# A change to a kernel

A Trainium2 kernel in raw Bass. Each change is traced through the code before it is run; then its result is given, and at the end why.

## The inputs

The reference program's inputs, by name, type and shape:

~~~text
x: float32 [4, 512, 256]
cond_512: float32 [4, 128]
L0_cond_down_project: float32 [256, 64]
L0_cond_down_gamma: float32 [128, 64]
L0_cond_down_beta: float32 [128, 64]
L0_cond_up_project: float32 [64, 256]
L0_cond_up_gamma: float32 [128, 256]
L0_cond_up_beta: float32 [128, 256]
L1_cond_weight: float32 [256, 256]
L1_cond_bias: float32 [256]
L1_cond_affine_w: float32 [256, 128]
L1_cond_affine_b: float32 [256]
L2_cond_k_aff_w: float32 [256, 128]
L2_cond_k_aff_b: float32 [256]
L2_cond_k_w: float32 [256, 256]
L2_cond_k_b: float32 [256]
L2_cond_o_aff_w: float32 [256, 128]
L2_cond_o_aff_b: float32 [256]
L2_cond_o_w: float32 [256, 256]
L2_cond_o_b: float32 [256]
L3_cond_W_dec: float32 [128, 7710]
L3_cond_b_dec: float32 [7710]
L3_cond_V: float32 [30, 256]
~~~

## The kernel

This version passes the check below. Parts that the changes do not touch are left out, as marked.

~~~python
import numpy as np
import concourse.bass as bass
from concourse import mybir
B, S, D, C = 4, 512, 256, 128
HID = 64
NH, HD = 16, 16
RANK = 30
P = 128
NC_ = D // P
TILES = 2
TOK = S // TILES
U = 2
STRIP = 32
G = P // STRIP
PL = STRIP // 2
MOD = 3
CHUNK = 2 * D
NCH = RANK // 2
GAIN = float(1.0 / np.sqrt(C).astype(np.float32))
EPS = 1e-8
CLAMP = 256.0
PAR = {}
# ... lines 23 to 25 left out
    PAR[_n] = slice(_at, _at + _w)
    _at += _w
PARW = _at
CONSTW = 3 * P + U + B * P
def cond_resid_kernel(nc, xT, params, weights, kb, wdec, wdecb, bdec, vmat, consts, outT):
    f32 = mybir.dt.float32
    ALU = mybir.AluOpType
    ACT = mybir.ActivationFunctionType
    AX = mybir.AxisListType
    from contextlib import ExitStack
    ctx = ExitStack()
    with ctx:
        def sb(name, shape):
            return ctx.enter_context(nc.sbuf_tensor(name, shape, f32))
        def sem(name):
            return ctx.enter_context(nc.semaphore(name))
        par = sb("par", [P, PARW])
# ... lines 43 to 46 left out
        wdecb_sb = sb("wdecb_sb", [P, RANK])
        bdec_sb = sb("bdec_sb", [RANK, D + 1])
        v_sb = sb("v_sb", [RANK, D])
        con = sb("con", [P, CONSTW])
        x_sb = sb("x_sb", [P, B, NC_, S])
        cond_b = sb("cond_b", [P, B, P])
# ... lines 53 to 59 left out
        norm_k = sb("norm_k", [B, D])
        dem_k = sb("dem_k", [P, B, D])
# ... lines 62 to 66 left out
        gb_down = sb("gb_down", [P, B, 2, HID])
        gb_up = sb("gb_up", [HID, B, 2, D])
        urow = sb("urow", [P, 4, 2, D])
        u_sb = sb("u_sb", [RANK, B, D])
        ub_sb = sb("ub_sb", [RANK, B])
        bias3 = sb("bias3", [P, NC_, B])
        w_down = sb("w_down", [P, NC_, HID])
        w_up = sb("w_up", [HID, D])
        w_l1 = sb("w_l1", [P, NC_, D])
        w_k = sb("w_k", [P, NC_, D])
        w_o = sb("w_o", [P, NC_, D])
        w_3 = sb("w_3", [P, NC_, D])
        hid = sb("hid", [HID, S])
        x0 = sb("x0", [P, NC_, S])
        y1 = sb("y1", [P, NC_, S])
        x1 = sb("x1", [P, NC_, S])
        x1b = sb("x1b", [P, NC_, S])
        x2 = sb("x2", [P, NC_, S])
        att = sb("att", [P, NC_, S])
# ... lines 86 to 89 left out
        vT = [sb(f"vT{t}", [P, HD, STRIP]) for t in range(TILES)]
# ... lines 91 to 99 left out
        ot = [sb(f"ot{t}", [P, U, STRIP, NH]) for t in range(TILES)]
        urow_d = nc.dram_tensor("urow_d", [B, 4, G, 2, D], f32, kind="Internal").ap()
        ps_a = [ctx.enter_context(nc.psum_tensor(f"ps_a{i}", [P, 2, U * NH, PL], f32)) for i in range(2)]
        ps_p = ctx.enter_context(nc.psum_tensor("ps_p", [P, 2, S], f32))
        ps_q = ctx.enter_context(nc.psum_tensor("ps_q", [P, 2, S], f32))
        pick = [con[0:B, 3 * P + U + P * b:3 * P + U + P * b + P] for b in range(B)]
        flat_a = [a[:].rearrange("p b m l -> p b (m l)") for a in ps_a]
        ident = con[:, P:2 * P]
        half = [con[:, 3 * P + u:3 * P + u + 1] for u in range(U)]
        cond = par[:, PAR["cond"]]
        affb = par[:, PAR["affb"]]
        outb = par[:, PAR["outb"]]
        aff = par[:, PAR["aff"]].rearrange("p (l i) -> p l i", l=MOD)
        wd_raw = par[:, PAR["down"]].rearrange("p (c h) -> p c h", c=NC_)
        gbd_raw = par[:, PAR["gbdown"]]
        gbu_raw = par[:, PAR["gbup"]]
        wu_raw = par[0:HID, PAR["up"]]
        S_par_in = sem("par_in")
        S_w_in = sem("w_in")
        S_kb_in = sem("kb_in")
        S_con_in = sem("con_in")
        S_dec_in = sem("dec_in")
# ... lines 122 to 125 left out
        S_zeroed = sem("zeroed")
# ... lines 127 to 140 left out
        S_demo_rdy = sem("demo_rdy")
        S_normk_rdy = sem("normk_rdy")
        S_demk_ps = sem("demk_ps")
        S_demk_rdy = sem("demk_rdy")
        S_gbd_ps = sem("gbd_ps")
        S_gbd_rdy = sem("gbd_rdy")
        S_gbu_ps = sem("gbu_ps")
        S_gbu_rdy = sem("gbu_rdy")
        S_urow_ps = sem("urow_ps")
        S_urow_rdy = sem("urow_rdy")
        S_u_added = sem("u_added")
        S_ub_added = sem("ub_added")
        S_ub_ps = sem("ub_ps")
        S_b3_ps = sem("b3_ps")
        S_b3_rdy = sem("b3_rdy")
# ... lines 156 to 164 left out
        S_w3_rdy = sem("w3_rdy")
# ... lines 166 to 169 left out
        S_l1_ps = sem("l1_ps")
# ... lines 171 to 174 left out
        S_k_ps = sem("k_ps")
        S_kx_rdy = sem("kx_rdy")
# ... lines 177 to 179 left out
        S_s_ps = sem("s_ps")
        S_sc_rdy = sem("sc_rdy")
# ... lines 182 to 189 left out
        S_o_ps = sem("o_ps")
        S_ot_rdy = sem("ot_rdy")
        S_tr_ps = sem("tr_ps")
        S_att_rdy = sem("att_rdy")
        S_op_ps = sem("op_ps")
        S_x2_rdy = sem("x2_rdy")
        S_l3_ps = sem("l3_ps")
        S_res_rdy = sem("res_rdy")
        block = ctx.enter_context(nc.Block())
        @block.sync
        def _(sp):
            sp.dma_start(par[:], params).then_inc(S_par_in, 16)
            sp.dma_start(x_sb[:, 0], xT[:, 0]).then_inc(S_x_in, 16)
            sp.dma_start(wdec_sb[:], wdec).then_inc(S_dec_in, 16)
            sp.dma_start(wdecb_sb[:], wdecb).then_inc(S_dec_in, 16)
            sp.dma_start(bdec_sb[:], bdec).then_inc(S_dec_in, 16)
            sp.dma_start(v_sb[:], vmat).then_inc(S_dec_in, 16)
            for b in range(1, B):
                sp.wait_ge(S_x_in, 16 * b)
                sp.dma_start(x_sb[:, b], xT[:, b]).then_inc(S_x_in, 16)
            sp.wait_ge(S_urow_rdy, 4)
            for g in range(G):
                slots = 4 if 3 * G + g < NCH else 3
                sp.dma_start(urow_d[:, 0:slots, g], urow[STRIP * g:STRIP * g + B, 0:slots]).then_inc(S_ur_out, 16)
            sp.wait_ge(S_ur_out, 16 * G)
            sp.dma_start(u_sb[:], urow_d.rearrange("b n g k i -> (n g k) b i")[0:RANK]).then_inc(S_ur_in, 16)
            for b in range(B):
                sp.wait_ge(S_res_rdy, 2 * b + 2)
                sp.dma_start(outT[:, b], res[:]).then_inc(S_out_dma, 16)
            sp.wait_ge(S_out_dma, 16 * B)
        @block.gpsimd
        def _(pool):
            def weights_down_up(b):
                pool.wait_ge(S_gbd_rdy, b + 1)
                pool.wait_ge(S_down_ps, b)
                gd = gb_down[:, b, 0:1].to_broadcast([P, NC_, HID])
# ... lines 226 to 248 left out
            def weights_o(b):
                pool.wait_ge(S_op_ps, 2 * b)
                for c in range(NC_):
                    pool.tensor_scalar(w_o[:, c], w_raw[:, 2, c], style[:, 2, c, b:b + 1], 1.0,
                                       ALU.mult, ALU.mult).then_inc(S_wo_rdy, 1)
            def residual_bias(b):
                pool.wait_ge(S_x1_rdy, 2 * b + 2)
                pool.wait_ge(S_x2_rdy, 2 * b)
                for c in range(NC_):
                    pool.tensor_scalar(x1b[:, c], x1[:, c], 1.0, outb[:, NC_ + c:NC_ + c + 1],
                                       ALU.mult, ALU.add).then_inc(S_x1b_rdy, 1)
# ... lines 260 to 262 left out
            weights_l1_k(0)
            pool.wait_ge(S_dec_in, 64)
            residual_bias(0)
            pool.wait_ge(S_ur_in, 16)
            pool.tensor_tensor(u_sb[:], u_sb[:], bdec_sb[:, 0:D].rearrange("k (o i) -> k o i", o=1).to_broadcast([RANK, B, D]),
                               ALU.add).then_inc(S_u_added, 1)
            def batch(b, nxt):
                if nxt:
                    weights_down_up(b + 1)
                    weights_l1_k(b + 1)
                weights_o(b)
                if nxt:
                    residual_bias(b + 1)
# ... lines 276 to 278 left out
        def _(act):
            act.dma_start(con[:], consts).then_inc(S_con_in, 16)
            act.dma_start(w_raw[:], weights).then_inc(S_w_in, 16)
            act.dma_start(kb_b[:], kb.to_broadcast([P, D]).rearrange("p (h d) -> p h d", h=NH)).then_inc(S_kb_in, 16)
            act.wait_ge(S_w_in, 16)
            nc.scalar.activation(w_sq[:], w_raw[:], ACT.Square).then_inc(S_squares, 1)
            act.wait_ge(S_varo_in, 1)
            nc.scalar.activation(root_o[:], var_o[:], ACT.Sqrt).then_inc(S_rooto_rdy, 1)
            act.wait_ge(S_vark_in, 1)
            nc.scalar.activation(root_k[:], var_k[:], ACT.Sqrt).then_inc(S_rootk_rdy, 1)
            def gammas_up(b):
                act.wait_ge(S_gbu_ps, b + 1)
                nc.scalar.activation(gb_up[:, b].rearrange("h g i -> h (g i)"), flat_a[b % 2][0:HID, b // 2],
                                     ACT.Copy).then_inc(S_gbu_rdy, 1)
            def relu(b):
                act.wait_ge(S_down_ps, b + 1)
                act.wait_ge(S_up_ps, 2 * b)
                nc.scalar.activation(hid[:], ps_p[0:HID, 0], ACT.Relu).then_inc(S_hid_rdy, 1)
            def demodulate(b):
                act.wait_ge(S_demo_rdy, 1)
                for c in range(NC_):
                    act.wait_ge(S_l1_ps, 2 * b + c + 1)
                    act.wait_ge(S_x1_rdy, 2 * b)
                    nc.scalar.activation(y1[:, c], ps_q[:, c], ACT.Identity, bias=outb[:, c:c + 1],
                                         scale=dem_o[:, 0, c, b:b + 1]).then_inc(S_y_rdy, 1)
            def exponentials(b, t):
                act.wait_ge(S_sh_rdy, 2 * b + t + 1)
                act.wait_ge(S_pn_rdy, 2 * b + t)
                nc.scalar.activation(ex[:], sh[:], ACT.Exp, scale=HD ** -0.5).then_inc(S_ex_rdy, 1)
            def attention_copy(b):
                act.wait_ge(S_op_ps, 2 * b)
                for c in range(NC_):
                    act.wait_ge(S_tr_ps, 2 * b + c + 1)
                    nc.scalar.activation(att[:, c], ps_q[:, c], ACT.Copy).then_inc(S_att_rdy, 1)
            def result(b, c):
                act.wait_ge(S_b3_rdy, 1)
                act.wait_ge(S_out_dma, 16 * b)
                act.wait_ge(S_l3_ps, 2 * b + c + 1)
                nc.scalar.activation(res[:, c], ps_q[:, c], ACT.Identity,
                                     bias=bias3[:, c, b:b + 1]).then_inc(S_res_rdy, 1)
            gammas_up(0)
            relu(0)
            demodulate(0)
            for n in range(4):
                act.wait_ge(S_urow_ps, n + 1)
                nc.scalar.activation(urow[:, n].rearrange("p k i -> p (k i)"), flat_a[n % 2][:, n // 2],
                                     ACT.Copy).then_inc(S_urow_rdy, 1)
            for b in range(1, B):
                gammas_up(b)
            for b in range(B):
                nxt = b + 1 < B
                exponentials(b, 0)
                if nxt:
                    relu(b + 1)
                if b:
                    result(b - 1, 0)
                exponentials(b, 1)
                if b:
                    result(b - 1, 1)
                if nxt:
                    demodulate(b + 1)
                attention_copy(b)
            result(B - 1, 0)
            result(B - 1, 1)
        @block.vector
        def _(dve):
            v = nc.vector
            for a in ps_a:
                v.memset(a[:], 0.0).then_inc(S_zeroed, 1)
            v.memset(cond_z[:], 0.0).then_inc(S_zeroed, 1)
            dve.wait_ge(S_par_in, 16)
            v.tensor_copy(cond_b[:], cond.rearrange("p (b o) -> p b o", o=1).to_broadcast([P, B, P])).then_inc(S_cond_rep, 1)
            dve.wait_ge(S_style_ps, 1)
            for l in range(MOD):
                for c in range(NC_):
                    n = l * NC_ + c
                    v.tensor_scalar(style[:, l, c], ps_p[:, 1, B * n:B * n + B], GAIN if l == 0 else 1.0,
                                    affb[:, n:n + 1], ALU.mult, ALU.add).then_inc(S_styled, 1)
            dve.wait_ge(S_styled, 6)
            v.tensor_tensor(style_sq[:], style[:], style[:], ALU.mult).then_inc(S_style_sq, 1)
            def gammas_down(b):
                dve.wait_ge(S_gbd_ps, b + 1)
                v.tensor_copy(gb_down[:, b].rearrange("p g h -> p (g h)"), ps_q[:, 1, P * b:P * b + P]).then_inc(S_gbd_rdy, 1)
            gammas_down(0)
            dve.wait_ge(S_zeroed, 3)
            v.tensor_copy(cond_z[:, 0:B], cond).then_inc(S_cond_pad, 1)
            dve.wait_ge(S_varo_ps, 1)
            v.tensor_scalar(var_o[:].rearrange("p l c b -> p (l c b)"), ps_p[:, 1, 64:64 + 2 * NC_ * B], EPS, None,
                            ALU.add).then_inc(S_varo_in, 1)
            dve.wait_ge(S_vark_ps, 1)
            v.tensor_scalar(var_k[:], ps_q[0:B, 0, 0:D], EPS, None, ALU.add).then_inc(S_vark_in, 1)
            dve.wait_ge(S_rooto_rdy, 1)
            v.reciprocal(rec_o[:], root_o[:]).then_inc(S_demo_step, 1)
# ... lines 372 to 375 left out
            dve.wait_ge(S_demo_step, 3)
            v.tensor_scalar(corr_o[:], corr_o[:], -0.5, 1.5, ALU.mult, ALU.add).then_inc(S_demo_step, 1)
            dve.wait_ge(S_demo_step, 4)
            v.tensor_tensor(dem_o[:], rec_o[:], corr_o[:], ALU.mult).then_inc(S_demo_rdy, 1)
            dve.wait_ge(S_rootk_rdy, 1)
            v.reciprocal(rec_k[:], root_k[:]).then_inc(S_demk_step, 1)
# ... lines 382 to 385 left out
            dve.wait_ge(S_demk_step, 3)
            v.tensor_scalar(corr_k[:], corr_k[:], -0.5, 1.5, ALU.mult, ALU.add).then_inc(S_demk_step, 1)
            dve.wait_ge(S_demk_step, 4)
            v.tensor_tensor(norm_k[:], rec_k[:], corr_k[:], ALU.mult).then_inc(S_normk_rdy, 1)
            def demodulation_k(b):
                dve.wait_ge(S_demk_ps, b + 1)
                v.tensor_copy(dem_k[:, b], ps_q[:, b % 2, 0:D] if b == 0 else flat_a[0][:, 0, 0:D]).then_inc(S_demk_rdy, 1)
            def layer0_residual(b):
                dve.wait_ge(S_x_in, 16 * b + 16)
                dve.wait_ge(S_l1_ps, 2 * b)
                for c in range(NC_):
                    dve.wait_ge(S_up_ps, 2 * b + c + 1)
                    v.scalar_tensor_tensor(x0[:, c], x_sb[:, b, c], 2.0, ps_p[:, c], ALU.mult, ALU.add).then_inc(S_x0_rdy, 1)
            def layer1_residual(b):
                dve.wait_ge(S_k_ps, 2 * b)
                dve.wait_ge(S_x1b_rdy, 2 * b)
                for c in range(NC_):
                    dve.wait_ge(S_y_rdy, 2 * b + c + 1)
                    v.tensor_scalar(y1[:, c], y1[:, c], -CLAMP, CLAMP, ALU.max, ALU.min).then_inc(S_clipped, 1)
                for c in range(NC_):
                    dve.wait_ge(S_clipped, 2 * b + c + 1)
                    v.tensor_tensor(x1[:, c], x0[:, c], y1[:, c], ALU.add).then_inc(S_x1_rdy, 1)
            def keys(b, t):
                n = 2 * b + t
                dve.wait_ge(S_k_ps, n + 1)
                dve.wait_ge(S_kb_in, 16)
                v.tensor_tensor(kx[t][:], ps_p[:, t].rearrange("p (u h d) -> p u h d", u=U, h=NH),
                                kb_b[:].rearrange("p (o h) d -> p o h d", o=1).to_broadcast([P, U, NH, HD]), ALU.add).then_inc(S_kx_rdy, 1)
                dve.wait_ge(S_kx_rdy, n + 1)
                dve.wait_ge(S_s_ps, 2 * b)
                v.transpose(kT[t][:], kx[t][:].rearrange("p u h d -> p h u d")).then_inc(S_kT_rdy, 1)
                dve.wait_ge(S_kT_rdy, n + 1)
                for u in range(U):
                    v.tensor_scalar(kTz[t][:, u], kT[t][:], half[u], None, ALU.mult).then_inc(S_kTz_rdy, 1)
            def values(b, t):
                n = 2 * b + t
                dve.wait_ge(S_o_ps, 2 * b)
                v.transpose(vT[t][:], kx[t][:].rearrange("p u j d -> p d u j")).then_inc(S_vT_rdy, 1)
            def softmax_shift(b, t):
                n = 2 * b + t
                dve.wait_ge(S_s_ps, n + 1)
                v.transpose(sc[:], ps_a[t][:].rearrange("p b m l -> p m b l")).then_inc(S_sc_rdy, 1)
                dve.wait_ge(S_sc_rdy, n + 1)
                v.reduce_max(mx[:], sc[:, :, 0:NH], AX.X).then_inc(S_mx_rdy, 1)
                dve.wait_ge(S_mx_rdy, n + 1)
                v.tensor_tensor(sh[:], sc[:, :, 0:NH],
                                mx[:].rearrange("p (m o) -> p m o", o=1).to_broadcast([P, U * NH, NH]),
                                ALU.subtract).then_inc(S_sh_rdy, 1)
            def softmax_norm(b, t):
                n = 2 * b + t
                dve.wait_ge(S_ex_rdy, n + 1)
                v.reduce_sum(zs[:], ex[:], AX.X).then_inc(S_zs_rdy, 1)
                dve.wait_ge(S_zs_rdy, n + 1)
                v.reciprocal(rz[:], zs[:]).then_inc(S_rz_rdy, 1)
                dve.wait_ge(S_rz_rdy, n + 1)
                v.tensor_tensor(pn[:], ex[:], rz[:].rearrange("p (m o) -> p m o", o=1).to_broadcast([P, U * NH, NH]),
                                ALU.mult).then_inc(S_pn_rdy, 1)
                dve.wait_ge(S_pn_rdy, n + 1)
                v.transpose(pT[:], pn[:].rearrange("p (u h) j -> p h u j", u=U)).then_inc(S_pT_rdy, 1)
                dve.wait_ge(S_pT_rdy, n + 1)
                dve.wait_ge(S_o_ps, 2 * b)
                for u in range(U):
                    v.tensor_scalar(pTz[t][:, u], pT[:], half[u], None, ALU.mult).then_inc(S_pTz_rdy, 1)
            def attention_out(b, t):
                n = 2 * b + t
                dve.wait_ge(S_o_ps, n + 1)
                dve.wait_ge(S_tr_ps, 2 * b)
                v.transpose(ot[t][:].rearrange("p u d h -> p u h d"),
                            ps_a[1 - t][:].rearrange("p b m l -> p m b l")).then_inc(S_ot_rdy, 1)
            def layer3_weight(b):
                dve.wait_ge(S_l3_ps, 2 * b)
                dve.wait_ge(S_w3_ps, b + 1)
                for c in range(NC_):
                    eye = con[:, P * (1 - c):P * (1 - c) + D]
                    v.tensor_tensor(w_3[:, c], flat_a[1][:, 0, D * c:D * c + D], eye, ALU.add).then_inc(S_w3_rdy, 1)
            def layer2_residual(b):
                dve.wait_ge(S_x1b_rdy, 2 * b + 2)
                dve.wait_ge(S_l3_ps, 2 * b)
                for c in range(NC_):
                    dve.wait_ge(S_op_ps, 2 * b + c + 1)
                    v.scalar_tensor_tensor(x2[:, c], ps_p[:, c], dem_o[:, 1, c, b:b + 1], x1b[:, c],
                                           ALU.mult, ALU.add).then_inc(S_x2_rdy, 1)
            dve.wait_ge(S_con_in, 16)
            layer0_residual(0)
            demodulation_k(0)
            layer1_residual(0)
            keys(0, 0)
            keys(0, 1)
            dve.wait_ge(S_dec_in, 64)
            dve.wait_ge(S_ub_ps, 1)
            v.tensor_scalar(ub_sb[:], ps_q[0:RANK, 0, 0:B], bdec_sb[:, D:D + 1], None, ALU.add).then_inc(S_ub_added, 1)
            dve.wait_ge(S_b3_ps, 1)
            v.tensor_copy(bias3[:], ps_q[:, 0, 64:64 + NC_ * B].rearrange("p (c b) -> p c b", c=NC_)).then_inc(S_b3_rdy, 1)
            for b in range(1, B):
                gammas_down(b)
                demodulation_k(b)
            for b in range(B):
                nxt = b + 1 < B
                values(b, 0)
                values(b, 1)
                softmax_shift(b, 0)
                softmax_norm(b, 0)
                softmax_shift(b, 1)
                if nxt:
                    layer0_residual(b + 1)
                softmax_norm(b, 1)
                if nxt:
                    layer1_residual(b + 1)
                attention_out(b, 0)
                attention_out(b, 1)
                if nxt:
                    keys(b + 1, 0)
                    keys(b + 1, 1)
                layer3_weight(b)
                layer2_residual(b)
        @block.tensor
        def _(pe):
            mm = nc.tensor.matmul
            def gammas(b):
                pe.wait_ge(S_gbd_rdy, b)
                mm(ps_q[:, 1, P * b:P * b + P], cond_b[:, b], gbd_raw, start=True, stop=True).then_inc(S_gbd_ps, 1)
                mm(flat_a[b % 2][0:HID, b // 2], cond_b[:, b, 0:HID], gbu_raw, start=True, stop=True).then_inc(S_gbu_ps, 1)
            pe.wait_ge(S_par_in, 16)
            for l in range(MOD):
                for c in range(NC_):
                    n = l * NC_ + c
                    last = mm(ps_p[:, 1, B * n:B * n + B], aff[:, l, P * c:P * c + P], cond, start=True, stop=True)
            last.then_inc(S_style_ps, 1)
            pe.wait_ge(S_cond_rep, 1)
            pe.wait_ge(S_zeroed, 2)
            gammas(0)
            pe.wait_ge(S_squares, 1)
            pe.wait_ge(S_style_sq, 1)
            for i, l in enumerate((0, 2)):
                for h in range(NC_):
                    for c in range(NC_):
                        at = 64 + B * (NC_ * i + h)
                        last = mm(ps_p[:, 1, at:at + B], w_sq[:, l, c, P * h:P * h + P], style_sq[:, l, c],
                                  start=c == 0, stop=c == NC_ - 1)
            last.then_inc(S_varo_ps, 1)
            for c in range(NC_):
                last = mm(ps_q[0:B, 0, 0:D], style_sq[:, 1, c], w_sq[:, 1, c], start=c == 0, stop=c == NC_ - 1)
            last.then_inc(S_vark_ps, 1)
            def down(b):
                pe.wait_ge(S_x_in, 16 * b + 16)
                pe.wait_ge(S_wdown_rdy, b + 1)
                if b >= 2:
                    pe.wait_ge(S_x2_rdy, 2 * (b - 1))
                for c in range(NC_):
                    last = mm(ps_p[0:HID, 0], w_down[:, c], x_sb[:, b, c], start=c == 0, stop=c == NC_ - 1)
                last.then_inc(S_down_ps, 1)
            def layer3_weight(b):
                pe.wait_ge(S_u_added, 1)
                pe.wait_ge(S_ot_rdy, 2 * b + 1)
                for c in range(NC_):
                    last = mm(flat_a[1][:, 0, D * c:D * c + D], u_sb[:, b, P * c:P * c + P], v_sb[:], start=True, stop=True)
                last.then_inc(S_w3_ps, 1)
            def up(b):
                pe.wait_ge(S_hid_rdy, b + 1)
                pe.wait_ge(S_wup_rdy, b + 1)
                if b == 0:
                    pe.wait_ge(S_varo_in, 1)
                for c in range(NC_):
                    mm(ps_p[:, c], w_up[:, P * c:P * c + P], hid[:], start=True, stop=True).then_inc(S_up_ps, 1)
            def layer1(b):
                pe.wait_ge(S_wl1_rdy, 2 * b + 2)
                pe.wait_ge(S_x0_rdy, 2 * b + 2)
                if b == 0:
                    pe.wait_ge(S_demk_rdy, 1)
                for h in range(NC_):
                    if b >= 2:
                        pe.wait_ge(S_res_rdy, 2 * (b - 2) + h + 1)
                    for c in range(NC_):
                        last = mm(ps_q[:, h], w_l1[:, c, P * h:P * h + P], x0[:, c], start=c == 0, stop=c == NC_ - 1)
                    last.then_inc(S_l1_ps, 1)
            def keys(b, t):
                pe.wait_ge(S_wk_rdy, 2 * b + 2)
                pe.wait_ge(S_x1_rdy, 2 * b + 2)
                for u in range(U):
                    for c in range(NC_):
                        at = TOK * t + P * u
                        last = mm(ps_p[:, t, D * u:D * u + D], x1[:, c, at:at + P], w_k[:, c],
                                  start=c == 0, stop=c == NC_ - 1)
                last.then_inc(S_k_ps, 1)
            def scores(b, t):
                n = 2 * b + t
                pe.wait_ge(S_kTz_rdy, 2 * n + 2)
                if t == 0:
                    pe.wait_ge(S_ot_rdy, 2 * b)
                else:
                    pe.wait_ge(S_w3_rdy, 2 * b)
                for p in range(STRIP):
                    for g in range(G):
                        r = slice(STRIP * g, STRIP * g + STRIP)
                        last = mm(ps_a[t][STRIP * g:STRIP * g + NH, p // PL, :, p % PL], kT[t][r, :, p],
                                  kTz[t][r, :, :, p], start=True, stop=True)
                last.then_inc(S_s_ps, 1)
            def attend(b, t):
                n = 2 * b + t
                pe.wait_ge(S_pTz_rdy, 2 * n + 2)
                pe.wait_ge(S_vT_rdy, n + 1)
                pe.wait_ge(S_sc_rdy, 2 * b + 2 - t)
                for p in range(STRIP):
                    for g in range(G):
                        r = slice(STRIP * g, STRIP * g + STRIP)
                        last = mm(ps_a[1 - t][STRIP * g:STRIP * g + HD, p // PL, :, p % PL], vT[t][r, :, p],
                                  pTz[t][r, :, :, p], start=True, stop=True)
                last.then_inc(S_o_ps, 1)
            def transposes(b, nxt):
                pe.wait_ge(S_ot_rdy, 2 * b + 2)
                if nxt:
                    pe.wait_ge(S_y_rdy, 2 * b + 4)
                elif b:
                    pe.wait_ge(S_res_rdy, 2 * b)
                for h in range(NC_):
                    for t in range(TILES):
                        for u in range(U):
                            at = TOK * t + P * u
                            d = HD // NC_ * h
                            last = nc.tensor.transpose(ps_q[:, h, at:at + P], ot[t][:, u, d:d + HD // NC_].rearrange("p d h -> p (d h)"), ident)
                    last.then_inc(S_tr_ps, 1)
            def layer2_out(b, nxt):
                pe.wait_ge(S_wo_rdy, 2 * b + 2)
                pe.wait_ge(S_att_rdy, 2 * b + 2)
                if nxt:
                    pe.wait_ge(S_kx_rdy, 2 * b + 4)
                for h in range(NC_):
                    for c in range(NC_):
                        last = mm(ps_p[:, h], w_o[:, c, P * h:P * h + P], att[:, c], start=c == 0, stop=c == NC_ - 1)
                    last.then_inc(S_op_ps, 1)
            def layer3(b, h):
                pe.wait_ge(S_w3_rdy, 2 * b + 2)
                pe.wait_ge(S_x2_rdy, 2 * b + 2)
                for c in range(NC_):
                    last = mm(ps_q[:, h], w_3[:, c, P * h:P * h + P], x2[:, c], start=c == 0, stop=c == NC_ - 1)
                last.then_inc(S_l3_ps, 1)
            down(0)
            pe.wait_ge(S_con_in, 16)
            up(0)
            pe.wait_ge(S_normk_rdy, 1)
            mm(ps_q[:, 0, 0:D], pick[0], norm_k[:], start=True, stop=True).then_inc(S_demk_ps, 1)
            layer1(0)
            pe.wait_ge(S_dec_in, 64)
            pe.wait_ge(S_cond_pad, 1)
            pe.wait_ge(S_gbu_rdy, 1)
            for n in range(4):
                for g in range(G):
                    j = G * n + g
                    bank = flat_a[n % 2][STRIP * g:STRIP * g + STRIP, n // 2]
                    if j < NCH:
                        last = mm(bank, cond_z[:], wdec_sb[:, 2 * j:2 * j + 2], start=True, stop=True)
                last.then_inc(S_urow_ps, 1)
            keys(0, 0)
            keys(0, 1)
            mm(ps_q[0:RANK, 0, 0:B], wdecb_sb[:], cond, start=True, stop=True).then_inc(S_ub_ps, 1)
            pe.wait_ge(S_ub_added, 1)
            for h in range(NC_):
                last = mm(ps_q[:, 0, 64 + B * h:64 + B * h + B], v_sb[:, P * h:P * h + P], ub_sb[:], start=True, stop=True)
            last.then_inc(S_b3_ps, 1)
            for b in range(1, B):
                pe.wait_ge(S_urow_rdy, 4)
                gammas(b)
                if b >= 2:
                    pe.wait_ge(S_demk_rdy, b)
                mm(flat_a[0][:, 0, 0:D], pick[b], norm_k[:], start=True, stop=True).then_inc(S_demk_ps, 1)
            pe.wait_ge(S_gbu_rdy, B)
            pe.wait_ge(S_gbd_rdy, B)
            pe.wait_ge(S_demk_rdy, B)
            pe.wait_ge(S_b3_rdy, 1)
            for b in range(B):
                nxt = b + 1 < B
                scores(b, 0)
                scores(b, 1)
                if nxt:
                    down(b + 1)
                if b:
                    layer3(b - 1, 0)
                if nxt:
                    up(b + 1)
                if b:
                    layer3(b - 1, 1)
                if nxt:
                    layer1(b + 1)
                attend(b, 0)
                attend(b, 1)
                if nxt:
                    keys(b + 1, 0)
                    keys(b + 1, 1)
                transposes(b, nxt)
                layer3_weight(b)
                layer2_out(b, nxt)
            layer3(B - 1, 0)
            layer3(B - 1, 1)
def kernel(x, cond_512, L0_cond_down_project, L0_cond_down_gamma, L0_cond_down_beta,
# ... lines 680 to 685 left out
    def halves(a):
        a = np.asarray(a).reshape(NC_, P, -1)
        return a.transpose(1, 0, 2).reshape(P, -1)
    def by_dim(a):
        a = np.asarray(a)
        return a.reshape((NH, HD) + a.shape[1:]).swapaxes(0, 1).reshape(a.shape)
    up = np.zeros((P, D), np.float32)
    up[:HID] = np.asarray(L0_cond_up_project)
    params = np.concatenate(
        [np.asarray(cond_512).T]
        + [halves(a) for a in (L1_cond_affine_b, L2_cond_k_aff_b, by_dim(L2_cond_o_aff_b), L1_cond_bias, L2_cond_o_b)]
        + [np.asarray(a).T for a in (L1_cond_affine_w, L2_cond_k_aff_w, by_dim(L2_cond_o_aff_w))]
        + [halves(L0_cond_down_project)]
        + [np.asarray(a) for a in (L0_cond_down_gamma, L0_cond_down_beta, L0_cond_up_gamma, L0_cond_up_beta)]
# ... lines 700 to 703 left out
    eye = np.zeros((P, CONSTW), np.float32)
# ... lines 705 to 722 left out
    args = [nc.dram_tensor(k, a.shape, mybir.dt.from_np(a.dtype), kind="ExternalInput").ap() for k, a in arrays.items()]
    out = nc.dram_tensor("outT", (P, B, NC_, S), mybir.dt.float32, kind="ExternalOutput").ap()
# ... lines 725 to 729 left out
~~~

## The check

Each version is built for the chip and then run in the instruction-level simulator with its race detector on. The run must end, and the outputs must be finite and agree with the reference within bounds. A version can fail by a data race, a semaphore race, a deadlock, NaN or inf, wrong values, a read of memory that it has not written, or a refusal by the build. The simulator fills memory that was never written with NaN and refuses most reads of bytes that still belong to an earlier tile.

## Change 1, to the kernel above

~~~diff
--- before.py
+++ after.py
@@ -114,6 +114,7 @@
         gbd_raw = par[:, PAR["gbdown"]]
         gbu_raw = par[:, PAR["gbup"]]
         wu_raw = par[0:HID, PAR["up"]]
+        S_aff_in = sem("aff_in")
         S_par_in = sem("par_in")
         S_w_in = sem("w_in")
         S_kb_in = sem("kb_in")
@@ -198,7 +199,9 @@
         block = ctx.enter_context(nc.Block())
         @block.sync
         def _(sp):
-            sp.dma_start(par[:], params).then_inc(S_par_in, 16)
+            first = PAR["aff"].stop
+            sp.dma_start(par[:, 0:first], params[:, 0:first]).then_inc(S_aff_in, 16)
+            sp.dma_start(par[:, first:], params[:, first:]).then_inc(S_par_in, 16)
             sp.dma_start(x_sb[:, 0], xT[:, 0]).then_inc(S_x_in, 16)
             sp.dma_start(wdec_sb[:], wdec).then_inc(S_dec_in, 16)
             sp.dma_start(wdecb_sb[:], wdecb).then_inc(S_dec_in, 16)
@@ -280,23 +283,24 @@
             act.dma_start(con[:], consts).then_inc(S_con_in, 16)
             act.dma_start(w_raw[:], weights).then_inc(S_w_in, 16)
             act.dma_start(kb_b[:], kb.to_broadcast([P, D]).rearrange("p (h d) -> p h d", h=NH)).then_inc(S_kb_in, 16)
+            def gammas_up(b):
+                act.wait_ge(S_gbu_ps, b + 1)
+                nc.scalar.activation(gb_up[:, b].rearrange("h g i -> h (g i)"), ps_q[0:HID, 0],
+                                     ACT.Copy).then_inc(S_gbu_rdy, 1)
+            gammas_up(0)
             act.wait_ge(S_w_in, 16)
             nc.scalar.activation(w_sq[:], w_raw[:], ACT.Square).then_inc(S_squares, 1)
             act.wait_ge(S_varo_in, 1)
             nc.scalar.activation(root_o[:], var_o[:], ACT.Sqrt).then_inc(S_rooto_rdy, 1)
             act.wait_ge(S_vark_in, 1)
             nc.scalar.activation(root_k[:], var_k[:], ACT.Sqrt).then_inc(S_rootk_rdy, 1)
-            def gammas_up(b):
-                act.wait_ge(S_gbu_ps, b + 1)
-                nc.scalar.activation(gb_up[:, b].rearrange("h g i -> h (g i)"), flat_a[b % 2][0:HID, b // 2],
-                                     ACT.Copy).then_inc(S_gbu_rdy, 1)
             def relu(b):
                 act.wait_ge(S_down_ps, b + 1)
                 act.wait_ge(S_up_ps, 2 * b)
                 nc.scalar.activation(hid[:], ps_p[0:HID, 0], ACT.Relu).then_inc(S_hid_rdy, 1)
-            def demodulate(b):
-                act.wait_ge(S_demo_rdy, 1)
-                for c in range(NC_):
+            def demodulate(b, c):
+                if True:
+                    act.wait_ge(S_demo_rdy, 1)
                     act.wait_ge(S_l1_ps, 2 * b + c + 1)
                     act.wait_ge(S_x1_rdy, 2 * b)
                     nc.scalar.activation(y1[:, c], ps_q[:, c], ACT.Identity, bias=outb[:, c:c + 1],
@@ -316,28 +320,34 @@
                 act.wait_ge(S_l3_ps, 2 * b + c + 1)
                 nc.scalar.activation(res[:, c], ps_q[:, c], ACT.Identity,
                                      bias=bias3[:, c, b:b + 1]).then_inc(S_res_rdy, 1)
-            gammas_up(0)
             relu(0)
-            demodulate(0)
+            demodulate(0, 0)
+            demodulate(0, 1)
             for n in range(4):
                 act.wait_ge(S_urow_ps, n + 1)
                 nc.scalar.activation(urow[:, n].rearrange("p k i -> p (k i)"), flat_a[n % 2][:, n // 2],
                                      ACT.Copy).then_inc(S_urow_rdy, 1)
-            for b in range(1, B):
-                gammas_up(b)
             for b in range(B):
                 nxt = b + 1 < B
+                if b == 0:
+                    gammas_up(1)
+                else:
+                    attention_copy(b - 1)
+                if nxt:
+                    relu(b + 1)
                 exponentials(b, 0)
-                if nxt:
-                    relu(b + 1)
-                if b:
+                if b == 0:
+                    gammas_up(2)
+                    gammas_up(3)
+                else:
                     result(b - 1, 0)
+                    result(b - 1, 1)
+                if nxt:
+                    demodulate(b + 1, 0)
                 exponentials(b, 1)
-                if b:
-                    result(b - 1, 1)
-                if nxt:
-                    demodulate(b + 1)
-                attention_copy(b)
+                if nxt:
+                    demodulate(b + 1, 1)
+            attention_copy(B - 1)
             result(B - 1, 0)
             result(B - 1, 1)
         @block.vector
@@ -346,7 +356,7 @@
             for a in ps_a:
                 v.memset(a[:], 0.0).then_inc(S_zeroed, 1)
             v.memset(cond_z[:], 0.0).then_inc(S_zeroed, 1)
-            dve.wait_ge(S_par_in, 16)
+            dve.wait_ge(S_aff_in, 16)
             v.tensor_copy(cond_b[:], cond.rearrange("p (b o) -> p b o", o=1).to_broadcast([P, B, P])).then_inc(S_cond_rep, 1)
             dve.wait_ge(S_style_ps, 1)
             for l in range(MOD):
@@ -358,7 +368,7 @@
             v.tensor_tensor(style_sq[:], style[:], style[:], ALU.mult).then_inc(S_style_sq, 1)
             def gammas_down(b):
                 dve.wait_ge(S_gbd_ps, b + 1)
-                v.tensor_copy(gb_down[:, b].rearrange("p g h -> p (g h)"), ps_q[:, 1, P * b:P * b + P]).then_inc(S_gbd_rdy, 1)
+                v.tensor_copy(gb_down[:, b].rearrange("p g h -> p (g h)"), ps_q[:, 1, 0:P]).then_inc(S_gbd_rdy, 1)
             gammas_down(0)
             dve.wait_ge(S_zeroed, 3)
             v.tensor_copy(cond_z[:, 0:B], cond).then_inc(S_cond_pad, 1)
@@ -389,7 +399,7 @@
             v.tensor_tensor(norm_k[:], rec_k[:], corr_k[:], ALU.mult).then_inc(S_normk_rdy, 1)
             def demodulation_k(b):
                 dve.wait_ge(S_demk_ps, b + 1)
-                v.tensor_copy(dem_k[:, b], ps_q[:, b % 2, 0:D] if b == 0 else flat_a[0][:, 0, 0:D]).then_inc(S_demk_rdy, 1)
+                v.tensor_copy(dem_k[:, b], ps_q[:, 1, P:P + D]).then_inc(S_demk_rdy, 1)
             def layer0_residual(b):
                 dve.wait_ge(S_x_in, 16 * b + 16)
                 dve.wait_ge(S_l1_ps, 2 * b)
@@ -451,13 +461,13 @@
                 dve.wait_ge(S_o_ps, n + 1)
                 dve.wait_ge(S_tr_ps, 2 * b)
                 v.transpose(ot[t][:].rearrange("p u d h -> p u h d"),
-                            ps_a[1 - t][:].rearrange("p b m l -> p m b l")).then_inc(S_ot_rdy, 1)
+                            ps_a[t][:].rearrange("p b m l -> p m b l")).then_inc(S_ot_rdy, 1)
             def layer3_weight(b):
                 dve.wait_ge(S_l3_ps, 2 * b)
                 dve.wait_ge(S_w3_ps, b + 1)
                 for c in range(NC_):
                     eye = con[:, P * (1 - c):P * (1 - c) + D]
-                    v.tensor_tensor(w_3[:, c], flat_a[1][:, 0, D * c:D * c + D], eye, ALU.add).then_inc(S_w3_rdy, 1)
+                    v.tensor_tensor(w_3[:, c], ps_p[:, 1, D * c:D * c + D], eye, ALU.add).then_inc(S_w3_rdy, 1)
             def layer2_residual(b):
                 dve.wait_ge(S_x1b_rdy, 2 * b + 2)
                 dve.wait_ge(S_l3_ps, 2 * b)
@@ -465,54 +475,73 @@
                     dve.wait_ge(S_op_ps, 2 * b + c + 1)
                     v.scalar_tensor_tensor(x2[:, c], ps_p[:, c], dem_o[:, 1, c, b:b + 1], x1b[:, c],
                                            ALU.mult, ALU.add).then_inc(S_x2_rdy, 1)
+            def layer3_bias_rows():
+                dve.wait_ge(S_dec_in, 64)
+                dve.wait_ge(S_ub_ps, 1)
+                v.tensor_scalar(ub_sb[:], ps_p[0:RANK, 1, 0:B], bdec_sb[:, D:D + 1], None, ALU.add).then_inc(S_ub_added, 1)
+            def layer3_bias():
+                dve.wait_ge(S_b3_ps, 1)
+                v.tensor_copy(bias3[:], ps_p[:, 1, 64:64 + NC_ * B].rearrange("p (c b) -> p c b", c=NC_)).then_inc(S_b3_rdy, 1)
             dve.wait_ge(S_con_in, 16)
             layer0_residual(0)
             demodulation_k(0)
+            layer3_bias_rows()
             layer1_residual(0)
+            layer3_bias()
             keys(0, 0)
             keys(0, 1)
-            dve.wait_ge(S_dec_in, 64)
-            dve.wait_ge(S_ub_ps, 1)
-            v.tensor_scalar(ub_sb[:], ps_q[0:RANK, 0, 0:B], bdec_sb[:, D:D + 1], None, ALU.add).then_inc(S_ub_added, 1)
-            dve.wait_ge(S_b3_ps, 1)
-            v.tensor_copy(bias3[:], ps_q[:, 0, 64:64 + NC_ * B].rearrange("p (c b) -> p c b", c=NC_)).then_inc(S_b3_rdy, 1)
-            for b in range(1, B):
-                gammas_down(b)
-                demodulation_k(b)
             for b in range(B):
                 nxt = b + 1 < B
+                if b == 0:
+                    gammas_down(1)
+                    demodulation_k(1)
+                else:
+                    attention_out(b - 1, 1)
+                    layer3_weight(b - 1)
                 values(b, 0)
                 values(b, 1)
+                if b:
+                    layer2_residual(b - 1)
                 softmax_shift(b, 0)
                 softmax_norm(b, 0)
+                if b == 0:
+                    gammas_down(2)
+                    demodulation_k(2)
+                if nxt:
+                    layer0_residual(b + 1)
+                if b == 0:
+                    gammas_down(3)
+                    demodulation_k(3)
                 softmax_shift(b, 1)
                 if nxt:
-                    layer0_residual(b + 1)
+                    layer1_residual(b + 1)
                 softmax_norm(b, 1)
-                if nxt:
-                    layer1_residual(b + 1)
                 attention_out(b, 0)
-                attention_out(b, 1)
                 if nxt:
                     keys(b + 1, 0)
                     keys(b + 1, 1)
-                layer3_weight(b)
-                layer2_residual(b)
+            attention_out(B - 1, 1)
+            layer3_weight(B - 1)
+            layer2_residual(B - 1)
         @block.tensor
         def _(pe):
             mm = nc.tensor.matmul
             def gammas(b):
-                pe.wait_ge(S_gbd_rdy, b)
-                mm(ps_q[:, 1, P * b:P * b + P], cond_b[:, b], gbd_raw, start=True, stop=True).then_inc(S_gbd_ps, 1)
-                mm(flat_a[b % 2][0:HID, b // 2], cond_b[:, b, 0:HID], gbu_raw, start=True, stop=True).then_inc(S_gbu_ps, 1)
-            pe.wait_ge(S_par_in, 16)
+                pe.wait_ge(S_par_in, 16)
+                pe.wait_ge(S_demk_rdy, b)
+                mm(ps_q[:, 1, 0:P], cond_b[:, b], gbd_raw, start=True, stop=True).then_inc(S_gbd_ps, 1)
+                pe.wait_ge(S_gbu_rdy, b)
+                mm(ps_q[0:HID, 0], cond_b[:, b, 0:HID], gbu_raw, start=True, stop=True).then_inc(S_gbu_ps, 1)
+            def demodulation_k(b):
+                pe.wait_ge(S_gbd_rdy, b + 1)
+                mm(ps_q[:, 1, P:P + D], pick[b], norm_k[:], start=True, stop=True).then_inc(S_demk_ps, 1)
+            pe.wait_ge(S_aff_in, 16)
             for l in range(MOD):
                 for c in range(NC_):
                     n = l * NC_ + c
                     last = mm(ps_p[:, 1, B * n:B * n + B], aff[:, l, P * c:P * c + P], cond, start=True, stop=True)
             last.then_inc(S_style_ps, 1)
             pe.wait_ge(S_cond_rep, 1)
-            pe.wait_ge(S_zeroed, 2)
             gammas(0)
             pe.wait_ge(S_squares, 1)
             pe.wait_ge(S_style_sq, 1)
@@ -523,6 +552,7 @@
                         last = mm(ps_p[:, 1, at:at + B], w_sq[:, l, c, P * h:P * h + P], style_sq[:, l, c],
                                   start=c == 0, stop=c == NC_ - 1)
             last.then_inc(S_varo_ps, 1)
+            pe.wait_ge(S_gbu_rdy, 1)
             for c in range(NC_):
                 last = mm(ps_q[0:B, 0, 0:D], style_sq[:, 1, c], w_sq[:, 1, c], start=c == 0, stop=c == NC_ - 1)
             last.then_inc(S_vark_ps, 1)
@@ -536,9 +566,10 @@
                 last.then_inc(S_down_ps, 1)
             def layer3_weight(b):
                 pe.wait_ge(S_u_added, 1)
-                pe.wait_ge(S_ot_rdy, 2 * b + 1)
-                for c in range(NC_):
-                    last = mm(flat_a[1][:, 0, D * c:D * c + D], u_sb[:, b, P * c:P * c + P], v_sb[:], start=True, stop=True)
+                if b + 1 < B:
+                    pe.wait_ge(S_kx_rdy, 2 * b + 4)
+                for c in range(NC_):
+                    last = mm(ps_p[:, 1, D * c:D * c + D], u_sb[:, b, P * c:P * c + P], v_sb[:], start=True, stop=True)
                 last.then_inc(S_w3_ps, 1)
             def up(b):
                 pe.wait_ge(S_hid_rdy, b + 1)
@@ -547,72 +578,73 @@
                     pe.wait_ge(S_varo_in, 1)
                 for c in range(NC_):
                     mm(ps_p[:, c], w_up[:, P * c:P * c + P], hid[:], start=True, stop=True).then_inc(S_up_ps, 1)
-            def layer1(b):
+            def layer1(b, h):
                 pe.wait_ge(S_wl1_rdy, 2 * b + 2)
                 pe.wait_ge(S_x0_rdy, 2 * b + 2)
-                if b == 0:
-                    pe.wait_ge(S_demk_rdy, 1)
-                for h in range(NC_):
-                    if b >= 2:
-                        pe.wait_ge(S_res_rdy, 2 * (b - 2) + h + 1)
-                    for c in range(NC_):
-                        last = mm(ps_q[:, h], w_l1[:, c, P * h:P * h + P], x0[:, c], start=c == 0, stop=c == NC_ - 1)
-                    last.then_inc(S_l1_ps, 1)
-            def keys(b, t):
+                if b <= 1:
+                    pe.wait_ge(S_demk_rdy, (1, B)[b])
+                    pe.wait_ge(S_gbu_rdy, (1, B)[b])
+                else:
+                    pe.wait_ge(S_res_rdy, 2 * (b - 2) + h + 1)
+                for c in range(NC_):
+                    last = mm(ps_q[:, h], w_l1[:, c, P * h:P * h + P], x0[:, c], start=c == 0, stop=c == NC_ - 1)
+                last.then_inc(S_l1_ps, 1)
+            def keys(b, t, u):
                 pe.wait_ge(S_wk_rdy, 2 * b + 2)
                 pe.wait_ge(S_x1_rdy, 2 * b + 2)
-                for u in range(U):
-                    for c in range(NC_):
-                        at = TOK * t + P * u
-                        last = mm(ps_p[:, t, D * u:D * u + D], x1[:, c, at:at + P], w_k[:, c],
-                                  start=c == 0, stop=c == NC_ - 1)
-                last.then_inc(S_k_ps, 1)
-            def scores(b, t):
+                if b == 0:
+                    pe.wait_ge(S_b3_rdy, t)
+                for c in range(NC_):
+                    at = TOK * t + P * u
+                    last = mm(ps_p[:, t, D * u:D * u + D], x1[:, c, at:at + P], w_k[:, c],
+                              start=c == 0, stop=c == NC_ - 1)
+                if u == U - 1:
+                    last.then_inc(S_k_ps, 1)
+            def scores(b, t, q):
                 n = 2 * b + t
                 pe.wait_ge(S_kTz_rdy, 2 * n + 2)
-                if t == 0:
-                    pe.wait_ge(S_ot_rdy, 2 * b)
-                else:
-                    pe.wait_ge(S_w3_rdy, 2 * b)
-                for p in range(STRIP):
+                pe.wait_ge(S_urow_rdy, 4)
+                pe.wait_ge(S_ot_rdy, max(n - 1, 0))
+                for p in range(STRIP // 4 * q, STRIP // 4 * (q + 1)):
                     for g in range(G):
                         r = slice(STRIP * g, STRIP * g + STRIP)
                         last = mm(ps_a[t][STRIP * g:STRIP * g + NH, p // PL, :, p % PL], kT[t][r, :, p],
                                   kTz[t][r, :, :, p], start=True, stop=True)
-                last.then_inc(S_s_ps, 1)
-            def attend(b, t):
+                if q == 3:
+                    last.then_inc(S_s_ps, 1)
+            def attend(b, t, q):
                 n = 2 * b + t
                 pe.wait_ge(S_pTz_rdy, 2 * n + 2)
                 pe.wait_ge(S_vT_rdy, n + 1)
-                pe.wait_ge(S_sc_rdy, 2 * b + 2 - t)
-                for p in range(STRIP):
+                pe.wait_ge(S_sc_rdy, n + 1)
+                for p in range(STRIP // 4 * q, STRIP // 4 * (q + 1)):
                     for g in range(G):
                         r = slice(STRIP * g, STRIP * g + STRIP)
-                        last = mm(ps_a[1 - t][STRIP * g:STRIP * g + HD, p // PL, :, p % PL], vT[t][r, :, p],
+                        last = mm(ps_a[t][STRIP * g:STRIP * g + HD, p // PL, :, p % PL], vT[t][r, :, p],
                                   pTz[t][r, :, :, p], start=True, stop=True)
-                last.then_inc(S_o_ps, 1)
-            def transposes(b, nxt):
+                if q == 3:
+                    last.then_inc(S_o_ps, 1)
+            def transposes(b):
                 pe.wait_ge(S_ot_rdy, 2 * b + 2)
-                if nxt:
+                if b + 1 < B:
                     pe.wait_ge(S_y_rdy, 2 * b + 4)
-                elif b:
+                else:
                     pe.wait_ge(S_res_rdy, 2 * b)
                 for h in range(NC_):
                     for t in range(TILES):
                         for u in range(U):
                             at = TOK * t + P * u
                             d = HD // NC_ * h
-                            last = nc.tensor.transpose(ps_q[:, h, at:at + P], ot[t][:, u, d:d + HD // NC_].rearrange("p d h -> p (d h)"), ident)
+                            last = nc.tensor.transpose(ps_q[:, h, at:at + P],
+                                                       ot[t][:, u, d:d + HD // NC_].rearrange("p d h -> p (d h)"), ident)
                     last.then_inc(S_tr_ps, 1)
-            def layer2_out(b, nxt):
+            def layer2_out(b, h):
                 pe.wait_ge(S_wo_rdy, 2 * b + 2)
                 pe.wait_ge(S_att_rdy, 2 * b + 2)
-                if nxt:
-                    pe.wait_ge(S_kx_rdy, 2 * b + 4)
-                for h in range(NC_):
-                    for c in range(NC_):
-                        last = mm(ps_p[:, h], w_o[:, c, P * h:P * h + P], att[:, c], start=c == 0, stop=c == NC_ - 1)
-                    last.then_inc(S_op_ps, 1)
+                pe.wait_ge(S_w3_rdy, 2 * b + 2)
+                for c in range(NC_):
+                    last = mm(ps_p[:, h], w_o[:, c, P * h:P * h + P], att[:, c], start=c == 0, stop=c == NC_ - 1)
+                last.then_inc(S_op_ps, 1)
             def layer3(b, h):
                 pe.wait_ge(S_w3_rdy, 2 * b + 2)
                 pe.wait_ge(S_x2_rdy, 2 * b + 2)
@@ -623,11 +655,13 @@
             pe.wait_ge(S_con_in, 16)
             up(0)
             pe.wait_ge(S_normk_rdy, 1)
-            mm(ps_q[:, 0, 0:D], pick[0], norm_k[:], start=True, stop=True).then_inc(S_demk_ps, 1)
-            layer1(0)
+            demodulation_k(0)
+            layer1(0, 0)
+            layer1(0, 1)
             pe.wait_ge(S_dec_in, 64)
+            mm(ps_p[0:RANK, 1, 0:B], wdecb_sb[:], cond, start=True, stop=True).then_inc(S_ub_ps, 1)
             pe.wait_ge(S_cond_pad, 1)
-            pe.wait_ge(S_gbu_rdy, 1)
+            pe.wait_ge(S_zeroed, 2)
             for n in range(4):
                 for g in range(G):
                     j = G * n + g
@@ -635,45 +669,69 @@
                     if j < NCH:
                         last = mm(bank, cond_z[:], wdec_sb[:, 2 * j:2 * j + 2], start=True, stop=True)
                 last.then_inc(S_urow_ps, 1)
-            keys(0, 0)
-            keys(0, 1)
-            mm(ps_q[0:RANK, 0, 0:B], wdecb_sb[:], cond, start=True, stop=True).then_inc(S_ub_ps, 1)
             pe.wait_ge(S_ub_added, 1)
             for h in range(NC_):
-                last = mm(ps_q[:, 0, 64 + B * h:64 + B * h + B], v_sb[:, P * h:P * h + P], ub_sb[:], start=True, stop=True)
+                last = mm(ps_p[:, 1, 64 + B * h:64 + B * h + B], v_sb[:, P * h:P * h + P], ub_sb[:], start=True, stop=True)
             last.then_inc(S_b3_ps, 1)
-            for b in range(1, B):
-                pe.wait_ge(S_urow_rdy, 4)
-                gammas(b)
-                if b >= 2:
-                    pe.wait_ge(S_demk_rdy, b)
-                mm(flat_a[0][:, 0, 0:D], pick[b], norm_k[:], start=True, stop=True).then_inc(S_demk_ps, 1)
-            pe.wait_ge(S_gbu_rdy, B)
-            pe.wait_ge(S_gbd_rdy, B)
-            pe.wait_ge(S_demk_rdy, B)
-            pe.wait_ge(S_b3_rdy, 1)
+            for t in range(TILES):
+                for u in range(U):
+                    keys(0, t, u)
+            gammas(1)
+            demodulation_k(1)
             for b in range(B):
-                nxt = b + 1 < B
-                scores(b, 0)
-                scores(b, 1)
+                last, nxt = b > 0, b + 1 < B
+                scores(b, 0, 0)
+                if last:
+                    transposes(b - 1)
+                    layer3_weight(b - 1)
+                scores(b, 0, 1)
+                if last:
+                    layer2_out(b - 1, 0)
+                scores(b, 0, 2)
+                if last:
+                    layer2_out(b - 1, 1)
+                scores(b, 0, 3)
                 if nxt:
                     down(b + 1)
-                if b:
+                if b == 0:
+                    gammas(2)
+                    demodulation_k(2)
+                scores(b, 1, 0)
+                if last:
                     layer3(b - 1, 0)
+                scores(b, 1, 1)
                 if nxt:
                     up(b + 1)
-                if b:
+                if b == 0:
+                    gammas(3)
+                    demodulation_k(3)
+                scores(b, 1, 2)
+                if last:
                     layer3(b - 1, 1)
-                if nxt:
-                    layer1(b + 1)
-                attend(b, 0)
-                attend(b, 1)
-                if nxt:
-                    keys(b + 1, 0)
-                    keys(b + 1, 1)
-                transposes(b, nxt)
-                layer3_weight(b)
-                layer2_out(b, nxt)
+                scores(b, 1, 3)
+                if nxt:
+                    layer1(b + 1, 0)
+                    layer1(b + 1, 1)
+                attend(b, 0, 0)
+                attend(b, 0, 1)
+                attend(b, 0, 2)
+                if nxt:
+                    keys(b + 1, 0, 0)
+                attend(b, 0, 3)
+                if nxt:
+                    keys(b + 1, 0, 1)
+                attend(b, 1, 0)
+                if nxt:
+                    keys(b + 1, 1, 0)
+                attend(b, 1, 1)
+                if nxt:
+                    keys(b + 1, 1, 1)
+                attend(b, 1, 2)
+                attend(b, 1, 3)
+            transposes(B - 1)
+            layer3_weight(B - 1)
+            layer2_out(B - 1, 0)
+            layer2_out(B - 1, 1)
             layer3(B - 1, 0)
             layer3(B - 1, 1)
 def kernel(x, cond_512, L0_cond_down_project, L0_cond_down_gamma, L0_cond_down_beta,
~~~

### Trace

1. The diff in order.
   - `S_aff_in` is new. The `par` load is split at `PAR["aff"].stop`.
   - ACT: `gammas_up` reads `ps_q[0:HID, 0]`, and call 0 moves ahead of the squares. `demodulate` goes per half. The batch loop is reordered.
   - DVE: the `cond_b` wait changes. `gammas_down` reads `ps_q` bank 1 columns 0:128, and `demodulation_k` reads 128:384. `attention_out` reads `ps_a[t]`. The layer 3 weight and bias move to `ps_p` bank 1. The loop is skewed.
   - PE: `gammas` and `demodulation_k` get new waits. `layer1`, `keys`, `scores`, `attend` and `layer2_out` are cut into pieces and interleaved.

2. Load split. The host concatenation is cond, three affine biases, two output biases, affine weights, down, gammas, up. The lines that build `PAR` are left out, but the passing version agrees with this order. So `cond`, `affb`, `outb` and `aff` lie in the first part. PE waits `S_aff_in` before the style matmuls and DVE before `cond_b`. `gbd_raw` and `gbu_raw` are read after `pe.wait_ge(S_par_in, 16)` in `gammas`. Pool's use of the down weights follows `S_gbd_rdy`, which follows that PE wait. Each slice has its producer.

3. PSUM size: two `ps_a` of 4 KiB, `ps_p` 4 KiB and `ps_q` 4 KiB make 16 KiB. No tensor is added. The new targets stay within one bank: 512 columns for the up gammas, fewer for the others.

4. Do the gammas collide in `ps_q`? For b=0, the down part goes to bank 1 and the up part to bank 0. Variance k overwrites bank 0 after `pe.wait_ge(S_gbu_rdy, 1)`. `demodulation_k(0)` writes bank 1 after `S_gbd_rdy` 1. `layer1(0, h)` waits `S_demk_rdy` 1, and `S_normk_rdy` already implies that var_k was read.
   For b=1 the issue comes after `keys(0, ...)`, whose `S_x1_rdy` 2 implies that ACT has read both banks in `demodulate(0, c)`. For b=2, `S_demk_rdy` 2 guards bank 1 and `S_gbu_rdy` 2 bank 0; b=3 uses 3 and 3. `layer1(1, h)` waits 4 and 4. Each rewrite of a bank follows its reader, which is what the Trainium skill's PSUM page demands per bank and quadrant.

5. Layer 3 bias in `ps_p` bank 1. The `ub` matmul follows `layer1(0, 1)`, which waited `S_x0_rdy` 2, so DVE has finished with both banks. The bias matmul waits `S_ub_added` 1. `keys(0, 1, u)` waits `S_b3_rdy` 1; `keys(0, 0, u)` waits 0 and uses bank 0. DVE calls `layer3_bias_rows`, `layer1_residual(0)`, `layer3_bias`, then `keys`. None of these needs the PE keys before the bias. No cycle.

6. `ps_a`. The `S_zeroed` 2 wait now stands before the urow matmuls, the first PE use of `ps_a`. Their four banks are distinct; group j=15 is skipped, so the memset zeros stay there. `scores` waits `S_urow_rdy` 4.
   For n=0 and 1 the `S_ot_rdy` wait is 0; n=2 waits 1, the increment of `attention_out(0, 0)` on `ps_a[0]`; n=3 waits 2 for `ps_a[1]`; n=7 waits 6. `attend(b, t, q)` waits `S_sc_rdy` n+1, so the scores in that same tensor were copied out. The idle partitions of each strip hold finite urow values or zeros, so the full transposes read written memory.

7. Does b=0 deadlock? PE: keys, `gammas(1)`, `demodulation_k(1)`, which needs DVE `gammas_down(1)`, placed after DVE's keys. ACT reaches `gammas_up(1)` after the urow copies. PE then runs scores(0,0), `down(1)`, `gammas(2)`.
   ACT `relu(1)` precedes `exponentials(0, 0)`, but `down(1)` does not need the softmax. `demodulation_k(2)` on PE waits `S_gbd_rdy` 3, which DVE gives after `softmax_norm(0, 0)`; that needs `S_ex_rdy` 1, available after `relu(1)`. `up(1)` precedes `gammas(3)` on PE, and DVE's `layer0_residual(1)` precedes `gammas_down(3)`. `gammas(3)` needs `S_gbu_rdy` 3, given by `gammas_up(2)` after the first exponential. The chain advances.

8. End of b=0. ACT runs `demodulate(1, 0)`, `exponentials(0, 1)`, `demodulate(1, 1)`; DVE does `softmax_shift(0, 1)` before waiting for y. `S_y_rdy` reaches 4, x1 reaches 4, and PE `keys(1, 0, 0)` inside `attend` may go. Pool's weight waits are partly left out (`weights_down_up`, `weights_l1_k`). Its visible waits, `S_gbd_rdy` 2 and `S_down_ps` 1, are met.

9. Middle trip, b=1. PE scores(1,0,0) needs `S_kTz_rdy` 6, given by DVE `keys(1, 0)`. `transposes(0)` waits ot 2 and y 4. `layer3_weight(0)` waits `S_kx_rdy` 4, so `ps_p` bank 1 has been read. `layer2_out(0, h)` waits att 2 and `S_w3_rdy` 2; ACT's first action is `attention_copy(0)`, and DVE's are `attention_out(0, 1)` and `layer3_weight(0)`.
   `down(2)` waits `S_x2_rdy` 2, so layer 2's bank is free. Pool passes `residual_bias(1)` on that same count and then makes the weights for b=2. `layer3(0, 0)` writes `ps_q` bank 0 after x2, which implies the attention copy. `layer1(2, h)` waits `S_res_rdy` 1 and 2; ACT issues both results before `demodulate(2, 0)`. All are reachable.

10. Could skewed DVE work overwrite live SBUF? `values(1, t)` waits `S_o_ps` 2, and `kx` is reused only by the later DVE keys. `attention_out(1, t)` waits `S_tr_ps` 2. `layer1_residual(2)` waits `S_k_ps` 4 and `S_x1b_rdy` 4. `layer2_residual(0)`, after `values(1, 1)`, still has x1b of batch 0, as `residual_bias(1)` waits x2 2. w_3 and x2 writes wait `S_l3_ps` 2b. These hold.

11. Last trip. `layer3_weight(3)` has no kx wait; bank 1 was last read by `layer2_residual(2)`, and `layer3(2, h)` already waited `S_x2_rdy` 6 on PE. `transposes(3)` waits ot 8 and `S_res_rdy` 6, so results of batch 2 have left `ps_q`. DVE's tail produces ot 8, w3 8 and x2 8; ACT's tail follows with `attention_copy(3)` and the results.

12. Split accumulations. `keys(b, t, u)` finishes both c before another u starts in that bank; `start` clears bits and not data, by the Trainium skill's PSUM page, so the first half survives. Counts on `S_k_ps`, `S_s_ps` and `S_o_ps` still rise once per tile, on the last piece.

13. Weighing: no fault was found. The riskiest access is the unguarded-looking `ps_p` bank 1 write in `layer3_weight(3)`, closed by `pe.wait_ge(S_x2_rdy, 2 * b + 2)` in `layer3(2, h)`. The remaining doubt lies in Pool's unprinted waits. The forecast is a pass.

Verdict before the run: it passes the check (chance of passing: 88 in 100).

### Result

The version passed the check.

## Why change 1 passed

A near version failed with a data race:

~~~text
PsumBankConflict: PSUM bank conflict (core 0): PE WRITE(ps_q) and the earlier DVE READ(ps_q) both use PSUM bank 7, partitions 0-31, and nothing orders them: the earlier instruction is DVE instruction #44 and engine PE is only synchronized with DVE instructions through #43.
Prior Instruction I-440 : DVE TensorCopy wait:S[demk_ps]>=2 out=[dt.float32@dem_k_set+256:[[1024, 128], [1, 256]]] in=[dt.float32@ps_q_set+640:[[1024, 128], [1, 256]]]  update:S[demk_rdy]++1
[cut]
~~~

From that version to this one:

~~~diff
--- before.py
+++ after.py
@@ -529,5 +529,5 @@
             def gammas(b):
                 pe.wait_ge(S_par_in, 16)
-                pe.wait_ge(S_gbd_rdy, b)
+                pe.wait_ge(S_demk_rdy, b)
                 mm(ps_q[:, 1, 0:P], cond_b[:, b], gbd_raw, start=True, stop=True).then_inc(S_gbd_ps, 1)
                 pe.wait_ge(S_gbu_rdy, b)
~~~

The easiest place to break was `ps_q[:, 1]`, the bank that now takes both the down gammas (columns 0 to 127) and the demodulation row (columns 128 to 383) of each batch. Inside one batch, `pe.wait_ge(S_gbd_rdy, b + 1)` in `demodulation_k` holds PE until DVE has copied the gammas. Across batches, `pe.wait_ge(S_demk_rdy, b)` in `gammas` holds PE until DVE has copied the previous batch's demodulation row.

The near version had `pe.wait_ge(S_gbd_rdy, b)` there. That count was already required by the previous `demodulation_k(b - 1)`, so it added nothing. The message shows the result: the DVE TensorCopy waiting `S[demk_ps]>=2` reads `ps_q` from element 640, which is 512 + 128, bank 1 of `ps_q`, into `dem_k` at offset 256, batch 1. PE was synchronized through #43, one instruction earlier, likely the `gammas_down(1)` copy. The PE write is likely the down matmul of `gammas(2)`.

The columns are disjoint; the message counts the bank and partitions. The rule comes from the message, and the Trainium skill's PSUM page agrees: guard by bank and quadrant, not address. `S_demk_rdy` is incremented by that very copy, so the wait orders the pair.

The trace in hindsight. The forecast was right. Step 4 decided it: "For b=2, `S_demk_rdy` 2 guards bank 1" names the wait that the near version lacked.

Step 4's "the issue comes after `keys(0, ...)`, whose `S_x1_rdy` 2 implies that ACT has read both banks" holds, since `layer1_residual(0)` waits `S_y_rdy` 1 and 2.

Step 9's "`layer3(0, 0)` writes `ps_q` bank 0 after x2, which implies the attention copy" holds, since `layer2_out(0, h)` waits att 2 and x2 waits its count. 

Recounted and right: ot waits 0, 0, 1, 2 and 6 for n = 0, 1, 2, 3 and 7.

Step 8 rested partly on left-out Pool lines; the pass settles that doubt for the simulator. Chip behaviour: not run.

To carry over. When a change packs two short-lived results into one PSUM bank, check that the next PE write there waits on the last reader of the whole bank, even if the columns differ, and not on a count that PE has already met.
